# A change to a kernel

A Trainium2 kernel in Tile. Each change is traced through the code before it is run; then its result is given, and at the end why.

## The inputs

From the reference program:

~~~python
kernel_name = 'mk_adj_ffn_d1_adj_256_b60fc5'
~~~

The reference program's inputs, by name, type and shape:

~~~text
x: float32 [4096, 256]
adj: float32 [4096, 4096]
L0_gnn_neigh_W: float32 [256, 256]
L0_gnn_lin_W: float32 [256, 512]
L0_ffn_ln1_w: float32 [256]
L0_ffn_ln2_w: float32 [256]
L0_ffn_wq: float32 [256, 256]
L0_ffn_wk: float32 [128, 256]
L0_ffn_wv: float32 [128, 256]
L0_ffn_wo: float32 [256, 256]
L0_ffn_router_w: float32 [8, 256]
L0_ffn_w1: float32 [8, 682, 256]
L0_ffn_w2: float32 [8, 256, 682]
L0_ffn_w3: float32 [8, 682, 256]
~~~

## The kernel

This version passes the check below. Parts that the changes do not touch are left out, as marked.

~~~python
from contextlib import ExitStack
from itertools import cycle
import concourse.bass as bass
import concourse.tile as tile
from concourse import mybir
from concourse.masks import make_identity, make_causal_mask
from concourse._compat import with_exitstack
F32 = mybir.dt.float32
I32 = mybir.dt.int32
SP = mybir.EngineType.SP
AF = mybir.ActivationFunctionType
ALU = mybir.AluOpType
AX = mybir.AxisListType
PSUM = bass.MemoryType.PSUM
P = 128
N = 4096
C = 256
NB = 8
TB = 4
NH, NKV, HD = 4, 2, 64
HEAD_ORDER = (0, 2, 1, 3)
NE = 8
HID = 682
NF = 5
TAIL = HID - NF * P
T0 = 64
ORDER = (3, 0, 4, 1, 5, 2, 6, 7)
W13 = 2 * NF * P + P
EPS_LN = 1e-5
EPS_RMS = 1e-6
LIMIT = 60.0
GR = 256
SM = 128
# ... lines 34 to 40 stand in the diff
TURNS = list(range(ALONE)) + [
    g for _, g in sorted(
        ((g - first + 0.5) / (end - first), g)
        for first, end in ((ALONE, NW - LAST), (NW, NM)) for g in range(first, end)
    )
] + list(range(NW - LAST, NW)) + list(range(NM, NG))
PADS = 512 + SM
REG = N + SM
ROW = C + 1 + NE
@with_exitstack
def fast_kernel(
    ctx: ExitStack,
    tc: tile.TileContext,
    x: bass.AP,
    adj: bass.AP,
    neigh_w: bass.AP,
    lin_t: bass.AP,
# ... lines 58 to 70 left out
):
    nc = tc.nc
    ctx.enter_context(tc.manual_schedule())
    const = ctx.enter_context(tc.tile_pool(name="const", bufs=1))
# ... lines 75 to 82 left out
    ones = const.tile([P, P], F32, name="ones")
    nc.gpsimd.memset(ones, 1.0)
# ... lines 85 to 87 left out
    lists = tc.dram_tile([NE * REG + SM, ROW], F32, name="lists")
    acc_dram = tc.dram_tile([N + SM, C], F32, name="acc_dram")
# ... lines 90 to 102 left out
    cos_l = const.tile([P, TB, HD // 2], F32, name="cos_l")
    sin_l = const.tile([P, TB, HD // 2], F32, name="sin_l")
# ... lines 105 to 112 left out
    qT = [
# ... lines 114 to 122 left out
    def stats(pool, b, tiles=range(TB)):
# ... lines 124 to 139 left out
    vv = [kvp.tile([P, TB, NKV * HD], F32, name=f"vv{b}") for b in range(NB)]
    def ratio(pool, b):
        r = pool.tile([P, TB, 1], F32, tag="ratio", name=f"ratio_{b}")
        nc.vector.reciprocal(r, both[b])
        nc.vector.tensor_mul(r, r, rstd[b])
        return r
    def rotated(pool, b, t, hT, pj, ro, r2, cs, sn, unscale):
# ... lines 147 to 154 left out
        qk = pj[:, 0:QK].rearrange("p (h s d) -> p h s d", s=2, d=HD // 2)
        nc.vector.tensor_mul(
            ro.rearrange("p h s d -> p (h s) d"), qk.rearrange("p h s d -> p (h s) d"),
            cs.to_broadcast([P, 12, HD // 2]),
        )
        for s in range(2):
            nc.vector.tensor_mul(
                r2[:, :, s, :], qk[:, :, 1 - s, :], sn.to_broadcast([P, 6, HD // 2])
# ... lines 163 to 173 left out
    def heads(pool, b, t, hT, ro, sq, tr):
# ... lines 175 to 184 left out
        nc.scalar.copy(qT[b][:, :, t * P : (t + 1) * P], trf[:, 0:2, :])
        nc.scalar.copy(kT[b][:, t * P : (t + 1) * P], trf[:, 2, :])
        nc.scalar.copy(vv[b][:, t, :], trf[:, 3, :])
    with (
        tc.tile_pool(name="gw", bufs=1) as gw,
        tc.tile_pool(name="adjs", bufs=3) as adjs,
        tc.tile_pool(name="gs", bufs=1) as gs,
        tc.tile_pool(name="gx", bufs=2) as gx,
        tc.tile_pool(name="g_tr", bufs=2, space=PSUM) as p_tr,
        tc.tile_pool(name="g_pj", bufs=2, space=PSUM) as p_pj,
        tc.tile_pool(name="g_acc0", bufs=2, space=PSUM) as p_acc0,
        tc.tile_pool(name="g_acc1", bufs=2, space=PSUM) as p_acc1,
    ):
# ... lines 198 to 207 left out
        wn_sb, l2_sb = qT[4][:, :, 0:C], qT[5][:, :, 0:C]
# ... lines 209 to 211 left out
        l1_sb = qT[6][:, :, 0:C]
# ... lines 213 to 219 left out
        def load_tables(b):
            for k, table, last_sb in (("cos", cos, cos_l), ("sin", sin, sin_l)):
                t = last_sb
                if b < NB - 1:
                    t = gx.tile([P, TB, HD // 2], F32, tag=k, name=f"{k}_{b}", bufs=1)
# ... lines 225 to 228 left out
        def load_rest():
# ... lines 230 to 235 left out
            for j in range(2):
                nc.sync.dma_start(wo_sb[j * HD : (j + 1) * HD], wo_h[j])
# ... lines 238 to 240 left out
        def scale_rest():
            for c in range(2):
                for at, end, ln in (
                    (0, QK, ln1_sb), (QK, QK + NE, ln2_sb), (QK + NE, 512 + NE, ln1_sb)
                ):
                    w = wqkv_sb[:, c, at:end]
                    nc.scalar.activation(w, w, AF.Copy, scale=ln[:, c : c + 1])
        def turn_wo():
            transposed_wo = qT[5][:, :, 0:C]
# ... lines 250 to 255 left out
            nc.scalar.copy(transposed_wo, tr.rearrange("p c j i -> p c (j i)"))
        def router_wo():
            transposed_wo = qT[5][:, :, 0:C]
# ... lines 259 to 265 left out
            nc.scalar.copy(
                router_sb[:, :, 0:NE], ps[:, 0 : 2 * NE].rearrange("p (j e) -> p j e", j=2)
            )
        def fold():
            for c in range(2):
# ... lines 271 to 276 left out
                nc.scalar.copy(m_sb[:, c, :], pm[:, :C])
# ... lines 278 to 286 left out
        AT = {number: divmod(n, 2) for n, (number, _, _) in enumerate(BY_BANK)}
        def transposed(src, dst):
            for h in range(2):
# ... lines 290 to 294 left out
                nc.scalar.copy(dst[:, :, cols], tr.rearrange("p c t i -> p c (t i)"))
# ... lines 296 to 307 left out
        def turned_x(b):
            turned[b] = qT[b % 4]
# ... lines 310 to 318 left out
        sums_at = [
            (
                *(qT[NB - 1][:, c].rearrange("p (k i) -> p k i", k=2) for c in range(2)),
# ... lines 322 to 330 left out
        def halve(n):
            if n == NB * NB:
                return
            a = blocks.pop(n)
# ... lines 335 to 351 left out
            if jb == NB - 1:
                ends = all_s[:, :, 0, :]
                nc.gpsimd.tensor_add(ends, ends, all_s[:, :, 1, :])
                nc.gpsimd.tensor_add(ends[:, 0], ends[:, 0], ends[:, 1])
        def features(b):
            fT = turned.pop(b)
            for t in range(TB if b + 1 < NB else 0):
                normed_x(b + 1, t)
            for h in range(2):
                pj = p_pj.tile([P, 2, C], F32, tag="pj", name=f"pf_{b}_{h}")
                for t in range(2):
                    for c in range(2):
                        at = (2 * h + t) * P
                        nc.tensor.matmul(
                            pj[:, t, :], fT[:, c, at : at + P], l1_sb[:, c, :],
# ... lines 367 to 370 left out
        def aggregate(b, steps):
            acc = [
                pool.tile([P, 2, 2 * P], F32, tag="acc", name=f"acc_{b}_{k}")
                for k, pool in enumerate((p_acc0, p_acc0, p_acc1, p_acc1))
            ]
            p = {number: acc[bank][:, at, :] for number, (bank, at) in AT.items()}
            u2 = u4 = neighbours[1][:, 0]
            u3 = neighbours[1][:, 1]
            for jb in range(NB):
                if b:
                    halve(b * NB + jb + 1)
                m = halves_of.pop(b * NB + jb)
                if jb == 0 and b:
                    load_tables(b - 1)
                for i, (number, left, right) in enumerate(
                    BY_BANK if jb in (0, NB - 1) else PRODUCTS
                ):
                    bank, at = AT[number]
                    for k in range(2):
                        nc.tensor.matmul(
                            acc[bank][:, at, :], g[jb][:, right, k, :], m[left][:, k, :],
                            start=(jb == 0 and k == 0 and at == 0),
                            stop=(jb == NB - 1 and k == 1),
                            skip_group_check=True,
                        )
                    if i == 3:
                        if jb == NB - 1:
                            nc.scalar.copy(u2, p[1])
# ... lines 399 to 403 left out
                for step in steps.get((jb, "end"), ()):
# ... lines 405 to 410 left out
        def finish(b):
            made = {}
            def sums():
                tr = p_tr.tile([P, 2, 2, P], F32, tag="tr", name=f"degT_{b}")
                for t in range(TB):
                    nc.tensor.matmul(
                        tr[32 * t : 32 * (t + 1), 0, 0, :], ones[:, 0:32],
                        all_s[:, t // 2, 0, t % 2 * P : (t % 2 + 1) * P],
                        start=True, stop=True, skip_group_check=True, tile_position=(0, 32 * t),
                    )
                made["degT"] = gx.tile([P, P], F32, tag="degT", name=f"degs_{b}", bufs=1)
                nc.scalar.copy(made["degT"], tr[:, 0, 0, :])
            def degrees():
# ... lines 424 to 429 left out
                nc.vector.reciprocal(deg, deg)
# ... lines 431 to 446 left out
            return sums, degrees, linear
        def qkv(b):
# ... lines 449 to 462 left out
            def turn():
                made["hT"] = qT[b]
# ... lines 465 to 467 left out
            def rotate(t):
                pj = p_pj.tile([P, 512], F32, tag="pj", name=f"pq_{b}_{t}")
                ro, r2 = (
                    gx.tile([P, 6, 2, HD // 2], F32, tag=tag, name=f"{tag}_{b}_{t}", bufs=n)
# ... lines 472 to 478 left out
            def turn_heads(t):
                tr = p_tr.tile([P, 2, 2, P], F32, tag="tr", name=f"trq_{b}_{t}")
                heads(gx, b, t, made["hT"], *made.pop(t), tr)
# ... lines 482 to 508 left out
        for jb in range(NB):
# ... lines 510 to 514 left out
            if jb + 3 < NB:
                steps[jb, "end"] = [lambda b=jb + 3: turned_x(b)]
# ... lines 517 to 521 left out
        for b in range(NB):
            sums, degrees, linear = finish(b)
            if b:
                steps = {0: behind, (0, "end"): at_end}
                *amid, behind = qkv(b - 1)
                for jb, fs in enumerate(amid):
                    steps[jb + 1] = fs
            steps[NB - 1, "end"] = [sums]
            aggregate(b, steps)
            at_end = [degrees, linear]
        for step in (*behind, *at_end):
            step()
        load_tables(NB - 1)
    with (
        tc.tile_pool(name="sp", bufs=1) as sp,
        tc.tile_pool(name="eg", bufs=1) as eg,
        tc.tile_pool(name="ex", bufs=2) as ex,
        tc.tile_pool(name="ax", bufs=2) as ax,
        tc.tile_pool(name="a_sc0", bufs=1, space=PSUM) as p_sc0,
        tc.tile_pool(name="a_sc1", bufs=1, space=PSUM) as p_sc1,
        tc.tile_pool(name="a_sc2", bufs=1, space=PSUM) as p_sc2,
# ... lines 543 to 553 stand in the diff
            w = 512 - off
            ps = next(p_sc).tile([P, 2, 512], F32, tag="sc", name=f"sc_{b}_{p}_{s}")
            for j in range(2):
                hd = slice(j * HD, (j + 1) * HD)
                nc.tensor.matmul(
                    ps[:, j, :w], kT[sb][hd, i * P : (i + 1) * P], qT[b][hd, p, off:],
                    start=True, stop=True,
                )
            at = next(places) * 1024
            pt = pt_all[:, at : at + 1024].rearrange("p (j i) -> p j i", j=2)
            nc.scalar.activation(pt[:, :, :w], ps[:, :, :w], AF.Exp, scale=HD ** -0.5)
            if sb == b:
                nc.gpsimd.affine_select(
                    out=pt[:, :, 0:P], in_=pt[:, :, 0:P], pattern=[[0, 2], [1, P]],
                    compare_op=ALU.is_ge, fill=0.0, base=0, channel_multiplier=-1,
                )
            probs[b, p, s] = pt
        def totals(b, p, s):
# ... lines 572 to 578 stand in the diff
            before = probs[b, p, 0] if s == 1 and b else sums[b, p]
            nc.vector.tensor_add(
                sums[b, p][:, :, off:], before[:, :, off:], pt[:, :, : 512 - off]
            )
        def values(b, p, s):
            sb, i = divmod(s, TB)
            off = i * P if sb == b else 0
            pt = probs.pop((b, p, s))
            if s == 0:
                accs[b, p] = p_y.tile([P, 512], F32, tag="y", name=f"ya_{b}_{p}")
            for j in range(2):
                hd = slice(j * HD, (j + 1) * HD)
                nc.tensor.matmul(
                    accs[b, p][hd, off:], vv[sb][:, i, hd], pt[:, j, : 512 - off],
                    start=(s == 0), stop=(s == TB * b + TB - 1),
                )
# ... lines 595 to 612 stand in the diff
                normed(row[:, t, 0:C], b, t, rstd[b][:, t])
            flats[b] = row
        def project(b, h):
            x2 = flats[b][:, 2 * h : 2 * h + 2, 0:C]
            ps = p_ms.tile([P, 2, C], F32, tag="ms", name=f"po_{b}_{h}")
            for t in range(2):
                for c in range(2):
                    nc.tensor.matmul(
                        ps[:, t, :], ys[b, c][:, (2 * h + t) * P : (2 * h + t + 1) * P],
                        wo_sb[:, c, :], start=(c == 0), stop=(c == 1),
                    )
            nc.vector.tensor_add(x2, x2, ps)
        def residual(b):
            nc.gpsimd.tensor_add(res[b], res[b], flats[b][:, :, 0:C])
            put = nc.sync.dma_start(acc_blocks[b], res[b])
            if b == ORDER[-1]:
                free(put, "first sums", "the tokens of the first groups are others")
                join(put, "last x")
        def squared(b, h):
            if h == 0:
                squares[b] = ax.tile([P, TB, 1], F32, tag="ss", name=f"ss_{b}")
            for t in range(2 * h, 2 * h + 2):
                nc.scalar.activation(
                    qT[b][:, 0, 0:C], flats[b][:, t, 0:C], AF.Square, accum_out=squares[b][:, t]
                )
            if h == 1:
                power(squares[b], squares[b], 1.0 / C, EPS_RMS)
        def small(tag, b, n=NE):
            return ax.tile([P, TB, n], F32, tag=tag, name=f"{tag}_{b}")
        def over(v):
            return v.to_broadcast([P, TB, NE])
        def logits(b):
            ps = p_ms.tile([P, P], F32, tag="ms", name=f"lgT_{b}")
            for c in range(2):
                for t in range(TB):
                    nc.tensor.matmul(
                        ps[32 * t : 32 * (t + 1), :], router_sb[:, c, :],
                        ys[b, c][:, t * P : (t + 1) * P],
                        start=(c == 0), stop=(c == 1), skip_group_check=True,
                        tile_position=(0, 32 * t),
                    )
            lgT = ax.tile([P, P], F32, tag="lgT", name=f"lgs_{b}", bufs=1)
            nc.scalar.copy(lgT, ps)
            picks[b] = lgT
        def weigh(b):
            ri, lgT = squares.pop(b), picks[b]
            lg = p_ms.tile([P, TB, 32], F32, tag="ms", name=f"lg_{b}")
# ... lines 660 to 666 left out
            picks[b] = ri, pr
        def choose(b):
            pr = picks[b][1]
# ... lines 670 to 672 left out
            nc.vector.reciprocal(tot, tot)
# ... lines 674 to 694 left out
            den = small("r_den", b, 1)
            nc.vector.scalar_tensor_tensor(den, m1, 1e-9, m2, op0=ALU.add, op1=ALU.add)
            nc.vector.reciprocal(den, den)
            took = small("r_took", b)
            nc.vector.tensor_add(took, oh1, oh2)
            chosen[b] = oh1, oh2, m1, m2, den, took
        def place(b):
            row = flats[b]
            oh1, oh2, m1, m2, den, took = chosen.pop(b)
            k = ORDER.index(b)
            pl = p_ms.tile([P, 2, TB, NE], F32, tag="ms", name=f"pl_{b}")
            for i, w in ((0, tri), (1, ones)):
# ... lines 707 to 710 left out
            counts = ax.tile([P, 2, TB, NE], F32, tag="r_counts", name=f"counts_{b}", bufs=1)
            nc.vector.tensor_copy(counts, pl)
            place = small("r_place", b)
            nc.vector.tensor_copy(place[:, 0, :], run[k])
            for t in range(TB):
                to = run[k + 1] if t == TB - 1 else place[:, t + 1, :]
                nc.vector.tensor_add(to, place[:, t, :], counts[:, 1, t, :])
            nc.vector.tensor_add(place, place, counts[:, 0])
            slots = ax.tile([P, 2, TB, 1], I32, tag="r_slots", name=f"slots_{b}")
            for i, oh in ((0, oh1), (1, oh2)):
                at = small("r_cand", b)
                nc.vector.tensor_mul(at, oh, place)
                sl = small(f"r_sl{i}", b, 1)
                nc.vector.tensor_reduce(sl, at, AX.X, ALU.add)
# ... lines 725 to 728 left out
            nc.vector.tensor_mul(row[:, :, C + 1 : ROW], oh1, over(den))
            chosen[b] = slots
        def scaled(b, t):
            row = flats[b]
            x2 = row[:, t, 0:C]
            nc.gpsimd.tensor_scalar(x2, x2, picks[b][0][:, t], None, op0=ALU.mult)
# ... lines 735 to 742 left out
        gap = ax.tile([P, 1], F32, name="gap", bufs=1)
        def scatter(b, t, k):
            nc.gpsimd.memset(gap, 0.0)
            put = nc.gpsimd.indirect_dma_start(
                out=lists[:, :],
                out_offset=bass.IndirectOffsetOnAxis(ap=chosen[b][:, k, t, :], axis=0),
                in_=flats[b][:, t, :], in_offset=None,
            )
            free(put, "rows", "no two rows have the same place")
            join(put, "rows")
            if b == ORDER[-1]:
                free(put, "first reads", "the rows of the first groups are others")
                join(put, "late writes")
        hTs = [eg.tile([P, NF + 1, GR], F32, name=f"hT{n}") for n in range(2)]
        for t in hTs:
            nc.gpsimd.memset(t[:, NF, :], 0.0)
        def after(b):
            return [
                [None, lambda: inputs(b)],
                [None],
                [lambda: project(b, 0)],
                [lambda: project(b, 1)],
                [lambda: logits(b), lambda: squared(b, 0)],
                [None, lambda: squared(b, 1), lambda: residual(b)],
                [lambda: weigh(b)],
                [None],
                [None, lambda: choose(b)],
                [None, lambda: scaled(b, 0)],
                [None, lambda: scaled(b, 1)],
                [lambda: place(b), lambda: scaled(b, 2)],
                [None, lambda: scaled(b, 3), lambda: scatter(b, 0, 0)],
                [None, lambda: scatter(b, 0, 1), lambda: scatter(b, 1, 0)],
                [None, lambda: scatter(b, 1, 1), lambda: scatter(b, 2, 0)],
                [None, lambda: scatter(b, 2, 1), lambda: scatter(b, 3, 0)],
                [None, lambda: scatter(b, 3, 1)],
            ]
        def last_qkv():
            b, made = NB - 1, {}
            def scales():
                stats(ax, b)
# ... lines 783 to 785 left out
            def norm():
                made["h0"] = ax.tile([P, TB, ROW], F32, tag="row", name="h0_l")
                for t in range(TB):
                    normed(made["h0"][:, t, 0:C], b, t, both[b][:, t])
                made["ratio"] = ratio(ax, b)
                made["hT"] = qT[b]
            def turned(h):
                tr = p_ms.tile([P, 2, 2, P], F32, tag="ms", name=f"tr_l{h}")
# ... lines 794 to 798 left out
                nc.scalar.copy(
# ... lines 800 to 802 left out
            def rotate(t):
                pj = p_ms.tile([P, 512], F32, tag="ms", name=f"pq_l{t}")
                room = hTs[t % 2]
                ro, r2 = (
                    room.rearrange("p k i -> p (k i)")[:, k : k + 384].rearrange(
                        "p (h s d) -> p h s d", s=2, d=HD // 2
# ... lines 809 to 811 left out
                made[t] = ro, rotated(
                    ax, b, t, made["hT"], pj, ro, r2,
                    cos_l[:, t, None, :], sin_l[:, t, None, :], made["ratio"],
                )
            def turn_heads(t):
                tr = p_ms.tile([P, 2, 2, P], F32, tag="ms", name=f"trq_l{t}")
                heads(ax, b, t, made["hT"], *made.pop(t), tr)
# ... lines 819 to 827 left out
        def guard():
            six = {}
            def first():
                tn = p_ms.tile([P, 2, 2, P], F32, tag="ms", name="tn")
                nc.tensor.transpose(tn[0:6, 0, 0, :], norms, ident)
                six["top"] = ax.tile([6, 1], F32, tag="top", name="top", bufs=1)
                nc.vector.tensor_reduce(six["top"], tn[0:6, 0, 0, :], AX.X, ALU.max)
            def second():
                tn = p_ms.tile([P, 2, 2, P], F32, tag="ms", name="tn2")
                nc.tensor.transpose(tn[0:1, 0, 0, 0:6], six["top"], ident[0:6, 0:6])
                top = ax.tile([1, 6], F32, tag="six", name="six", bufs=1)
                nc.vector.tensor_copy(top, tn[0:1, 0, 0, 0:6])
                qk2 = ax.tile([1, 2, 2], F32, tag="qk2", name="qk2", bufs=1)
                nc.vector.tensor_mul(
                    qk2, top[:, 0:4].rearrange("o (p j) -> o p j", j=2),
                    top[:, None, 4:6].to_broadcast([1, 2, 2]),
                )
                most = ax.tile([1, 1], F32, tag="most", name="most", bufs=1)
                nc.vector.tensor_reduce(most, qk2.rearrange("o p j -> o (p j)"), AX.X, ALU.max)
                nc.vector.tensor_scalar(most, most, 64.0 * LIMIT * LIMIT, None, op0=ALU.is_le)
                nc.vector.tensor_scalar(
# ... lines 849 to 855 stand in the diff
            pad[:, C : C + 1].bitcast(I32), pattern=[[0, 1]], base=N, channel_multiplier=1
        )
        nc.sync.dma_start(lists[NE * REG :, :], pad)
        def step_iota(name, n, first, step):
            t = eg.tile([P, n], F32, name=name)
            nc.gpsimd.iota(
                t, pattern=[[step, n]], base=first, channel_multiplier=0,
                allow_small_or_imprecise_dtypes=True,
            )
            return t
        limits = {size: step_iota(f"limits{size}", N // size, 0, size) for size in (GR, SM)}
        groups = step_iota("groups", NG - NW, 0, 1)
        starts = {size: step_iota(f"starts{size}", NG - NW, 0, size) for size in (GR, SM)}
        base = eg.tile([P, NE + 1], F32, name="base")
        nc.gpsimd.iota(
            base, pattern=[[REG, NE + 1]], base=0, channel_multiplier=0,
            allow_small_or_imprecise_dtypes=True,
# ... lines 873 to 876 left out
        def make_table(b, whole, g0, n):
            size = GR if whole else SM
# ... lines 879 to 885 left out
            nc.vector.tensor_tensor(
                more, left[:, :, None].to_broadcast([P, NE, most]),
                limits[size][:, None, :].to_broadcast([P, NE, most]), op=ALU.is_gt,
# ... lines 889 to 892 left out
            ends = eg.tile([P, NE], F32, tag="ends", name="ends" + k)
            nc.vector.tensor_tensor_scan(
                ends, ones[:, 0:NE], ngf, 0.0, op0=ALU.mult, op1=ALU.add
            )
            past = eg.tile([P, n, NE], F32, tag="past", name="past" + k)
            nc.vector.tensor_tensor(
                past, ends[:, None, :].to_broadcast([P, n, NE]),
                groups[:, 0:n, None].to_broadcast([P, n, NE]), op=ALU.is_le,
# ... lines 901 to 909 left out
            nc.vector.tensor_mul(skips, past, skip[:, None, :].to_broadcast([P, n, NE]))
# ... lines 911 to 927 left out
            if whole:
                nc.vector.tensor_scalar_min(ends, ends, float(n))
                nc.vector.tensor_sub(left[:, 1:NE], ends[:, 1:NE], ends[:, 0 : NE - 1])
                nc.vector.tensor_copy(left[:, 0:1], ends[:, 0:1])
# ... lines 932 to 934 left out
            else:
                rest = eg.tile([1, 1], F32, name="rest")
                nc.vector.tensor_scalar(
                    rest, ends[0:1, NE - 1 : NE], float(n - RARE), None, op0=ALU.is_gt
                )
                nc.vector.tensor_max(rest, rest, too_large)
                nc.vector.tensor_copy(left_over, rest)
# ... lines 942 to 948 left out
        def write_pads():
            for e in range(NE):
                at = entry(pads_at[0:1, e : e + 1], e * REG + N - 512)
                put = nc.sync.dma_start(
                    lists[bass.ds(at, PADS), :].rearrange("(k p) c -> p k c", p=P),
                    pad[:, None, :].to_broadcast([P, PADS // P, ROW]),
                )
                free(put, "first reads", "the rows of the first groups come before the list's end")
                join(put, "late writes")
                free(put, "pads", "each is past the end of another list")
# ... lines 959 to 966 left out
        for n in range(2):
            at = n * (2 * W13 + W2)
            at13 += (pt_all[:, at : at + 2 * W13],)
            at2 += (pt_all[:, at + 2 * W13 : at + 2 * W13 + W2],)
        w13s = [a.rearrange("p (c w) -> p c w", c=2) for a in at13]
        w2s = [a.rearrange("p (k c) -> p k c", k=NF + 1) for a in at2]
        rows, hidden_of, inputs_of, expert_of = {}, {}, {}, {}
        def halves(i):
            return HALF if i < NW else 1
        def load13(k):
            i = TURNS[k]
            expert_of[i] = entry(table[0:1, 1, i : i + 1], NE - 1)
            nc.sync.dma_start(
                w13s[k % 5], w13[bass.ds(expert_of[i], 1)].rearrange("o p c w -> p (o c) w")
            )
        def load2(k):
            i = TURNS[k]
            nc.sync.dma_start(
                w2s[k % 5],
                w2[bass.ds(expert_of.pop(i), 1)].rearrange("o p k c -> p (o k) c"),
            )
        def load_rows(k):
# ... lines 989 to 995 stand in the diff
            if i < NA:
                free(get, "late writes", "the rows of the first groups are whole by then")
                join(get, "first reads")
            rows[i] = r
        def prepare(k, pool=p_y, tag="y"):
            i = TURNS[k]
            n = halves(i)
            tr = pool.tile([P, 2, n, P], F32, tag=tag, name=f"tx_{i}")
            for h in range(n):
                for c in range(2):
                    nc.tensor.transpose(
                        tr[:, c, h, :], rows[i][:, h, c * P : (c + 1) * P], ident
                    )
            xT = ex.tile([P, 2, n * P], F32, tag="xT", name=f"xT_{i}")
            for c in range(2):
                nc.scalar.activation(
# ... lines 1012 to 1017 left out
        def split(k, hT):
# ... lines 1019 to 1027 left out
            for n, s in enumerate(("S1", "S2", "S4")):
                m[s] = kT[first + n][:, 0 : 3 * P].rearrange("p (j i) -> p j i", j=3)
            for n, s in enumerate(("T1", "T2", "T4")):
# ... lines 1031 to 1041 left out
        def seven_products(k):
            i = TURNS[k]
            m = parts_of.pop(k)
            HC = C // 2
            banks = [
                pool.tile([P, 4, HC], F32, tag=tag, name=f"ye_{i}_{tag}")
                for pool, tag in ((p_y, "y"), (p_ms, "ms"))
# ... lines 1049 to 1053 left out
            ):
                n = len(p)
                p[number] = banks[n // 4][:, n % 4, :]
                for j in range(3):
                    nc.tensor.matmul(
                        p[number], m[left][:, j, :], m[right][:, j, :],
                        start=(n % 4 == 0 and j == 0), stop=(j == 2), skip_group_check=True,
# ... lines 1061 to 1064 left out
            nc.scalar.copy(u2, p[1])
# ... lines 1066 to 1073 left out
        def hidden(k, step=None, behind=None):
            i = TURNS[k]
            n = halves(i) * P
            w13_sb, xT = w13s[k % 5], inputs_of.pop(i)
            hT = hTs[k % 2][:, :, 0:n]
            free_bank = k >= SEVEN[0]
            for q in range(0, NF + 1, 2):
                ps = next(p_sc).tile([P, 2, 2, GR], F32, tag="sc", name=f"h_{i}_{q}")
# ... lines 1082 to 1089 left out
                si = ax.tile([P, 2, n], F32, tag="rden", name=f"si_{i}_{q}")
# ... lines 1091 to 1102 left out
            if behind is not None and free_bank:
                prepare(behind, p_ms, "ms")
# ... lines 1105 to 1107 left out
        def combine(k):
# ... lines 1109 to 1111 left out
            hT = hidden_of.pop(i)
            r = rows.pop(i)
            pick = ex.tile([P, n, NE], F32, tag="pick", name=f"pick_{i}")
            nc.vector.tensor_mul(
                pick, r[:, 0:n, C + 1 : ROW], mine[:, i : i + 1, :].to_broadcast([P, n, NE])
            )
            gt = ex.tile([P, n, 1], F32, tag="gt", name=f"gt_{i}")
            nc.vector.tensor_reduce(gt, pick, AX.X, ALU.add)
            y = ax.tile([P, HALF, C], F32, tag="yT1", name=f"y_{i}")
# ... lines 1121 to 1124 left out
            else:
                ps = [
                    pool.tile([P, HALF, C], F32, tag=tag, name=f"ye_{i}_{tag}")
                    for pool, tag in ((p_ms, "ms"), (p_y, "y"))[0 if last else 1 :]
# ... lines 1129 to 1138 left out
            for h in range(n):
# ... lines 1140 to 1149 left out
                at = bass.IndirectOffsetOnAxis(ap=r[:, h, C : C + 1].bitcast(I32), axis=0)
                nc.gpsimd.memset(gap, 0.0)
                put = nc.gpsimd.indirect_dma_start(
                    out=(acc_dram if k < NM - LAST else out)[:, :],
                    out_offset=at,
# ... lines 1155 to 1160 left out
                if i < NA:
                    free(put, "last x", "the tokens of the first groups are others")
                    join(put, "first sums")
# ... lines 1164 to 1174 left out
            load_rows(3)
        runs = [(b, p, s) for b in ORDER for p in range(2) for s in range(0, TB * b + TB, TB)]
        later, taken = {}, set()
        def at(n, steps):
            for fs in steps:
                if fs[0] is None:
                    fs = fs[1:]
                else:
                    while n in taken:
                        n += 1
                    taken.add(n)
                later.setdefault(n, []).extend(fs)
                n += 1
            return n
        def place_for_steps(n):
            for f in later.pop(n, []):
# ... lines 1191 to 1205 stand in the diff
            scores(*runs[0][:2], i)
        for n, (b, p, s) in enumerate(runs):
            ahead = TB if s == TB * b else TB // 2
            for i in range(ahead):
                totals(b, p, s + i)
            if n + 1 < len(runs):
                for i in range(TB):
                    scores(*runs[n + 1][:2], runs[n + 1][2] + i)
            place_for_steps(2 * n)
            for i in range(ahead, TB):
                totals(b, p, s + i)
            for i in range(TB):
                values(b, p, s + i)
# ... lines 1219 to 1225 stand in the diff
        def step():
            for f in next(rest, []):
                f()
        load13(2)
        load2(2)
        load13(3)
        load2(3)
        load13(4)
        for k in range(NM):
            if k == NM - 1:
                between = iter([lambda: None, lambda: combine(k - 1)])
            hidden(
                k, step if k < NM - 1 else lambda: next(between)(),
                k + 1 if k + 1 < NM else None,
            )
            step()
# ... lines 1242 to 1266 left out
):
    nc = tc.nc
    const = ctx.enter_context(tc.tile_pool(name="y_const", bufs=1))
    sb = ctx.enter_context(tc.tile_pool(name="y_sb", bufs=2))
    p_h = ctx.enter_context(tc.tile_pool(name="y_h", bufs=4, space=PSUM))
    p_y = ctx.enter_context(tc.tile_pool(name="y_y", bufs=2, space=PSUM))
# ... lines 1273 to 1275 left out
    tiles = const.tile([P, N // P], F32, name="y_tiles")
# ... lines 1277 to 1281 left out
    ys, numbers = [], []
# ... lines 1283 to 1289 left out
    for i in range(RARE):
        at = entry(table[0:1, 0, i : i + 1], NE * REG)
        r = sb.tile([P, ROW], F32, tag="r", name=f"y_rows_{i}")
        nc.sync.dma_start(r, lists[bass.ds(at, P), :])
# ... lines 1294 to 1326 left out
        for q in range(NF + 1):
            rows = slice(0, P) if q < NF else slice(T0, T0 + TAIL)
            nc.tensor.matmul(
                ps, hT[rows, q, :], w2_sb[rows, q, :], start=(q == 0), stop=(q == NF)
            )
        pick = sb.tile([P, NE], F32, tag="pick", name=f"y_pick_{i}")
        nc.vector.tensor_mul(pick, r[:, C + 1 : ROW], mine[:, i, :])
# ... lines 1334 to 1337 left out
        ys.append(y)
# ... lines 1339 to 1343 left out
    for t in range(N // P):
        ps = p_y.tile([P, C], F32, tag="y", name=f"y_add_{t}")
        for i in range(RARE):
# ... lines 1347 to 1350 left out
            nc.tensor.matmul(ps, mask, ys[i], start=(i == 0), stop=(i == RARE - 1))
# ... lines 1352 to 1373 left out
):
    nc = tc.nc
    const = ctx.enter_context(tc.tile_pool(name="z_const", bufs=1))
# ... lines 1377 to 1392 left out
    qT = [const.tile([P, 2, 512], F32, name=f"z_qT{b}") for b in range(NB)]
# ... lines 1394 to 1397 left out
    def layernorm_stats(pool, b):
# ... lines 1399 to 1404 left out
        nc.vector.reciprocal(mv[b][:, :, 1:2], sd)
# ... lines 1406 to 1410 left out
    def rms_scale(pool, src, b):
# ... lines 1412 to 1418 left out
        nc.vector.reciprocal(ri, rr)
# ... lines 1420 to 1423 left out
    vv = [kvp.tile([P, TB, NKV * HD], F32, name=f"z_vv{b}") for b in range(NB)]
    with (
        tc.tile_pool(name="z_gw", bufs=1) as gw,
        tc.tile_pool(name="z_adjs", bufs=4) as adjs,
        tc.tile_pool(name="z_gx", bufs=2) as gx,
        tc.tile_pool(name="z_g_acc", bufs=4, space=PSUM) as p_acc,
        tc.tile_pool(name="z_g_tr", bufs=2, space=PSUM) as p_tr,
        tc.tile_pool(name="z_g_pj", bufs=2, space=PSUM) as p_pj,
    ):
# ... lines 1433 to 1446 left out
        cos_sb = gw.tile([P, NB * TB, HD // 2], F32, name="z_cos_sb")
        nc.scalar.dma_start(cos_sb, cos.rearrange("(t p) d -> p t d", p=P))
        sin_sb = gw.tile([P, NB * TB, HD // 2], F32, name="z_sin_sb")
# ... lines 1450 to 1463 left out
        def transposed(src, dst, scale):
            for h in range(2):
# ... lines 1466 to 1472 left out
                if scale is None:
                    nc.scalar.copy(dst[:, :, cols], tr.rearrange("p c t i -> p c (t i)"))
# ... lines 1475 to 1480 left out
        def features(b):
# ... lines 1482 to 1488 left out
            for t in range(TB):
# ... lines 1490 to 1495 left out
                nc.scalar.copy(g[b][:, t, 0:C], pj[:, 0:C])
                nc.vector.tensor_add(res[b][:, t, :], res[b][:, t, :], pj[:, C : 2 * C])
        def aggregate(b):
# ... lines 1499 to 1509 left out
            for t in range(TB):
                deg = gx.tile([P, 2], F32, tag="deg", name=f"z_deg_{b}_{t}", bufs=4)
                nc.vector.tensor_scalar_add(deg[:, 0:1], acc[t][:, C : C + 1], 1.0)
                nc.vector.reciprocal(deg[:, 1:2], deg[:, 0:1])
# ... lines 1514 to 1517 left out
        def qkv(b):
# ... lines 1519 to 1529 left out
            for t in range(TB):
# ... lines 1531 to 1536 left out
                nc.scalar.copy(vv[b][:, t, :], pj[:, 384:512])
                qk = pj[:, 0:384].rearrange("p (h s d) -> p h s d", s=2, d=HD // 2)
                cs = cos_sb[:, b * TB + t, None, :]
                sn = sin_sb[:, b * TB + t, None, :]
                ro = gx.tile([P, 6, 2, HD // 2], F32, tag="ro", name=f"z_ro_{b}_{t}")
                r2 = gx.tile([P, 6, 2, HD // 2], F32, tag="r2", name=f"z_r2_{b}_{t}")
                nc.vector.tensor_mul(
                    ro.rearrange("p h s d -> p (h s) d"),
                    qk.rearrange("p h s d -> p (h s) d"),
                    cs.to_broadcast([P, 12, HD // 2]),
                )
                for s in range(2):
                    nc.vector.tensor_mul(
                        r2[:, :, s, :], qk[:, :, 1 - s, :], sn.to_broadcast([P, 6, HD // 2])
# ... lines 1551 to 1558 left out
                nc.scalar.copy(qT[b][:, :, t * P : (t + 1) * P], trf[:, 0:2, :])
# ... lines 1560 to 1567 left out
    with (
        tc.tile_pool(name="z_sp", bufs=4) as sp,
        tc.tile_pool(name="z_ax", bufs=2) as ax,
        tc.tile_pool(name="z_a_sc", bufs=3, space=PSUM) as p_sc,
        tc.tile_pool(name="z_a_tr", bufs=2, space=PSUM) as p_tr,
        tc.tile_pool(name="z_a_av", bufs=2, space=PSUM) as p_av,
        tc.tile_pool(name="z_a_ms", bufs=1, space=PSUM) as p_ms,
    ):
        probs, dens, avs, ys, flats = {}, {}, {}, {}, {}
        n_copies = [0]
        def scores(t, p):
            b, tt = divmod(t, TB)
            if p == 0:
                dens[t] = ax.tile([P, NH], F32, tag="den", name=f"z_den_{t}", bufs=3)
            s_sb = [sp.tile([P, N], F32, tag="s", name=f"z_s_{t}_{p}_{j}") for j in range(2)]
            mx = [ax.tile([P, NB + 2], F32, tag=f"mx{j}", name=f"z_mx_{t}_{p}_{j}") for j in range(2)]
            n = 0
            for sb in range(b + 1):
                w = 512 if sb < b else (tt + 1) * P
                pss = []
                for j in range(2):
                    ps = p_sc.tile([P, 512], F32, tag="sc", name=f"z_sc_{t}_{p}_{j}_{sb}")
                    hd = slice(j * HD, (j + 1) * HD)
                    nc.tensor.matmul(
                        ps[:, :w], qT[b][hd, p, tt * P : (tt + 1) * P], kT[sb][hd, :w],
# ... lines 1593 to 1596 left out
                for j in range(2):
                    if whole:
                        nc.vector.tensor_scalar(
                            s_sb[j][:, sb * 512 : sb * 512 + whole], pss[j][:, :whole],
                            HD ** -0.5, None, op0=ALU.mult, op1=ALU.max,
                            accum_out=mx[j][:, n : n + 1],
                        )
                    if sb == b:
                        diag = s_sb[j][:, t * P : (t + 1) * P]
                        nc.vector.scalar_tensor_tensor(
                            diag, pss[j][:, whole:w], HD ** -0.5, mask,
# ... lines 1608 to 1612 left out
            for j in range(2):
                neg = ax.tile([P, 1], F32, tag=f"neg{j}", name=f"z_neg_{t}_{p}_{j}")
                nc.vector.tensor_reduce(neg, mx[j][:, : n + 1], AX.X, ALU.max, negate=True)
                h = p + 2 * j
                nc.scalar.activation(
                    s_sb[j][:, : (t + 1) * P], s_sb[j][:, : (t + 1) * P], AF.Exp,
                    bias=neg, accum_out=dens[t][:, h : h + 1],
                )
            probs[t, p] = s_sb
        def values(t, p):
            b, tt = divmod(t, TB)
            if p == 0:
                avs[t] = p_av.tile([P, NH, HD], F32, tag="av", name=f"z_av_{t}")
            s_sb = probs.pop((t, p))
            units = [(j, sb) for j in range(2) for sb in range(b + 1)]
            pts = {}
            def transposes(u):
                j, sb = u
                k = TB if sb < b else tt + 1
                tr = p_tr.tile([P, TB, P], F32, tag="tr", name=f"z_trp_{t}_{p}_{j}_{sb}")
                for i in range(k):
                    s = sb * TB + i
                    nc.tensor.transpose(tr[:, i, :], s_sb[j][:, s * P : (s + 1) * P], ident)
                pt = ax.tile([P, TB, P], F32, tag="pt", name=f"z_pt_{t}_{p}_{j}_{sb}", bufs=3)
                if n_copies[0] % 5 < 3:
                    nc.scalar.copy(pt[:, :k, :], tr[:, :k, :])
                else:
                    nc.vector.tensor_copy(pt[:, :k, :], tr[:, :k, :])
                n_copies[0] += 1
                pts[u] = pt
            def products(u):
                j, sb = u
                pt = pts.pop(u)
                for i in range(TB if sb < b else tt + 1):
                    s = sb * TB + i
                    nc.tensor.matmul(
                        avs[t][:, p + 2 * j, :], pt[:, i, :],
                        vv[sb][:, i, j * HD : (j + 1) * HD],
                        start=(s == 0), stop=(s == t),
                    )
            transposes(units[0])
            for n, u in enumerate(units):
                if n + 1 < len(units):
                    transposes(units[n + 1])
                products(u)
            if p == 1:
                if tt == 0:
                    ys[b] = ax.tile([P, TB, NH, HD], F32, tag="y", name=f"z_y_{b}", bufs=1)
                rden = ax.tile([P, NH, 1], F32, tag="rden", name=f"z_rden_{t}")
                nc.vector.reciprocal(rden, dens.pop(t)[:, :, None])
                nc.vector.tensor_mul(
                    ys[b][:, tt], avs.pop(t), rden.to_broadcast([P, NH, HD])
                )
        def project(b):
            y = ys.pop(b).rearrange("p t h d -> p t (h d)")
            x2 = ax.tile([P, TB, C], F32, tag="x2", name=f"z_x2_{b}", bufs=1)
            for t in range(TB):
                layernorm(x2[:, t, :], b, t)
            for h in range(2):
# ... lines 1672 to 1677 left out
                yT = ax.tile([P, 2, 2, P], F32, tag="pt", name=f"z_yT_{b}_{h}", bufs=3)
                nc.scalar.copy(yT, tr)
                ps = p_ms.tile([P, 2, C], F32, tag="ms", name=f"z_po_{b}_{h}")
# ... lines 1681 to 1690 left out
            ri = rms_scale(ax, x2, b)
# ... lines 1692 to 1695 left out
            flats[b] = x2
        def route(b):
            x2 = flats.pop(b)
            flatT = qT[b]
# ... lines 1700 to 1712 left out
            lg = p_ms.tile([P, TB, NE], F32, tag="ms", name=f"z_lg_{b}")
# ... lines 1714 to 1719 left out
            def small(tag, n=NE):
                return ax.tile([P, TB, n], F32, tag=tag, name=f"z_{tag}_{b}", bufs=1)
            def over(v):
                return v.to_broadcast([P, TB, NE])
# ... lines 1724 to 1730 left out
            nc.vector.reciprocal(tot, tot)
# ... lines 1732 to 1748 left out
            den = small("r_den", 1)
            nc.vector.scalar_tensor_tensor(den, m1, 1e-9, m2, op0=ALU.add, op1=ALU.add)
            nc.vector.reciprocal(den, den)
# ... lines 1752 to 1754 left out
            nc.vector.tensor_mul(gate[b], oh1, over(den))
# ... lines 1756 to 1758 left out
        for n, (t, p) in enumerate(units):
            if n + 1 < len(units):
                scores(*units[n + 1])
            values(t, p)
            for f, b in later.pop(n, []):
# ... lines 1764 to 1771 left out
    with (
        tc.tile_pool(name="z_ew", bufs=2) as ew,
        tc.tile_pool(name="z_ex", bufs=2) as ex,
        tc.tile_pool(name="z_e_h", bufs=6, space=PSUM) as p_h,
        tc.tile_pool(name="z_e_y", bufs=2, space=PSUM) as p_y,
    ):
# ... lines 1778 to 1784 left out
        def hidden(e, b):
            w13_sb = weights[e][0]
            hT = ex.tile([P, NF + 1, 512], F32, tag="hT", name=f"z_hT_{e}_{b}")
            def product(m):
                ps = p_h.tile([P, 512], F32, tag="h", name=f"z_h_{e}_{b}_{m}")
                for c in range(2):
                    nc.tensor.matmul(
                        ps, w13_sb[:, c, m * P : (m + 1) * P], qT[b][:, c, :],
# ... lines 1793 to 1795 left out
            for k in range(NF):
                h1 = product(2 * k)
                h3 = product(2 * k + 1)
                si = ex.tile([P, 512], F32, tag="si", name=f"z_si_{e}_{b}_{k}", bufs=3)
# ... lines 1800 to 1802 left out
            si = ex.tile([P, 512], F32, tag="si", name=f"z_si_{e}_{b}_t", bufs=3)
# ... lines 1804 to 1808 left out
        def combine(e, b, hT):
            w2_sb = weights[e][1]
            for h in range(2):
                ps = p_y.tile([P, 2, C], F32, tag="y", name=f"z_ye_{e}_{b}_{h}")
                for t in range(2):
                    cols = slice((2 * h + t) * P, (2 * h + t + 1) * P)
                    for k in range(NF + 1):
                        rows = slice(0, P) if k < NF else slice(T0, T0 + TAIL)
                        nc.tensor.matmul(
                            ps[:, t, :], hT[rows, k, cols], w2_sb[rows, k, :],
# ... lines 1819 to 1829 left out
        before = None
# ... lines 1831 to 1854 left out
def _rope_tables():
    import numpy as np
    inv_freq = 1.0 / 10000.0 ** (np.arange(0, HD, 2, dtype=np.float32) / HD)
    freqs = np.outer(np.arange(N, dtype=np.float32), inv_freq)
    return np.cos(freqs).astype(np.float32), np.sin(freqs).astype(np.float32)
def _layout(i):
# ... lines 1861 to 1863 left out
    wq = i["L0_ffn_wq"].reshape(NH, HD, C)[list(HEAD_ORDER)].reshape(NH * HD, C)
# ... lines 1865 to 1895 left out
def kernel(**inputs):
# ... lines 1897 to 1902 left out
    for name, a in _layout(inputs).items():
# ... lines 1904 to 1915 left out
~~~

## The check

Each version is built for the chip and then run in the instruction-level simulator with its race detector on. The run must end, and the outputs must be finite and agree with the reference within bounds. A version can fail by a data race, a semaphore race, a deadlock, NaN or inf, wrong values, a read of memory that it has not written, or a refusal by the build. The simulator fills memory that was never written with NaN and refuses most reads of bytes that still belong to an earlier tile. Tile gives a tile its slot at its first write; tiles of one tag take their slots in the order in which the code first writes them, while other ready work may be reordered; a deadlock over slots is found when the kernel is built. The race detector takes semaphore waits and drains, with what follows from them, as order. Queue order serves between TensorE's matmuls and transposes, except in the row-tile case below; on another engine it does not order a compute instruction's write after an earlier compute instruction's read, whatever the distance. It also counts as data races, when nothing orders them, two engines on one PSUM bank and 32-partition quadrant, reads included; two matmuls from different row tiles of one tiling mode into one bank and quadrant; and two Pool instructions in which different Q7 cores both read or both write the same 16 partitions, the cores being counted from each operand's start partition. A wait on an engine's compute instruction covers its earlier compute instructions. Most reads of SBUF or PSUM bytes last written under another tensor's name are refused, padding included.

## Change 1, to the kernel above

~~~diff
--- before.py
+++ after.py
@@ -34,7 +34,7 @@
 NA = -((NE * (GR - 1) - 2 * (N - 512)) // GR)
 NW = -((NE * (GR - 1) - 2 * N) // GR)
 NG = NW + (2 * N - NW * GR + NE * (SM - 1)) // SM
-ALONE = 9
+ALONE = 10
 LAST = 5
 RARE = 4
 NM = NG - RARE
@@ -543,11 +543,19 @@
         tc.tile_pool(name="a_y", bufs=1, space=PSUM) as p_y,
         tc.tile_pool(name="a_ms", bufs=1, space=PSUM) as p_ms,
     ):
+        HALF = GR // P
         pt_all = sp.tile([P, 9 * 1024], F32, name="pt_all")
         places = cycle(range(9))
         p_sc = cycle((p_sc0, p_sc2, p_sc1))
-        probs, sums, accs, ys, flats, chosen, squares, picks = ({} for _ in range(8))
+        probs, sums, accs, ys, flats, chosen, squares, picks, narrows = ({} for _ in range(9))
         puts = []
+        sum_all = ax.tile([P, 2 * 1024], F32, name="sum_all", bufs=1)
+        rows_all = ex.tile([P, 5 * HALF * ROW], F32, name="rows_all", bufs=1)
+        sum_rooms = [
+            room.rearrange("p (j i) -> p j i", j=2)
+            for room in (sum_all[:, 0:1024], rows_all[:, 0:1024], sum_all[:, 1024:2048])
+        ]
+        inverses = tc.dram_tile([2, NH, 512], F32, name="inverses")
         def scores(b, p, s):
             sb, i = divmod(s, TB)
             off = i * P if sb == b else 0
@@ -572,7 +580,7 @@
             off = max(s - TB * b, 0) * P
             pt = probs[b, p, s]
             if s == 0:
-                sums[b, p] = ax.tile([P, 2, 512], F32, tag="sum", name=f"sum_{b}_{p}")
+                sums[b, p] = sum_rooms[(2 * ORDER.index(b) + p) % 3]
                 if b == 0:
                     nc.vector.tensor_copy(sums[b, p], pt)
                 return
@@ -595,18 +603,42 @@
         def unload(b, p):
             ys[b, p] = ax.tile([P, 512], F32, tag=f"yT{p}", name=f"yT_{b}_{p}")
             nc.scalar.copy(ys[b, p], accs.pop((b, p)))
-        def normalize(b, p):
-            den = p_ms.tile([P, 512], F32, tag="ms", name=f"dn_{b}_{p}")
-            total = sums.pop((b, p))
-            for j in range(2):
-                nc.tensor.matmul(
-                    den[j * HD : (j + 1) * HD, :], ones[:, 0:HD], total[:, j, :],
-                    start=True, stop=True,
-                )
-            rden = ax.tile([P, 512], F32, tag="rden", name=f"rden_{b}_{p}")
-            nc.scalar.copy(rden, den)
-            nc.vector.reciprocal(rden, rden)
-            nc.vector.tensor_mul(ys[b, p], ys[b, p], rden)
+        def denominators(b):
+            den = p_ms.tile([P, 512], F32, tag="ms", name=f"dn_{b}")
+            for p in range(2):
+                total = sums.pop((b, p))
+                for j in range(2):
+                    h = 2 * p + j
+                    nc.tensor.matmul(
+                        den[32 * h : 32 * (h + 1), :], ones[:, 0:32], total[:, j, :],
+                        start=True, stop=True, skip_group_check=True, tile_position=(0, 32 * h),
+                    )
+            dens = ax.tile([P, 512], F32, tag="rden", name=f"dens_{b}")
+            nc.scalar.copy(dens, den)
+            narrow = ax.tile([P, 16], F32, tag="narrow", name=f"narrow_{b}")
+            for h in range(NH):
+                nc.sync.dma_start(
+                    narrow[32 * h : 32 * (h + 1), :],
+                    dens[32 * h : 32 * h + 1, :].rearrange("o (k i) -> o k i", i=16),
+                )
+            narrows[b] = narrow
+        def inverted(b):
+            narrow = narrows.pop(b)
+            nc.vector.reciprocal(narrow, narrow)
+            at = ORDER.index(b) % 2
+            nc.sync.dma_start(
+                inverses[at].rearrange("h (k i) -> (h k) i", i=16), narrow
+            )
+            for p in range(2):
+                for j in range(2):
+                    h = 2 * p + j
+                    nc.sync.dma_start(
+                        qT[b][j * HD : (j + 1) * HD, p, :],
+                        inverses[at, h : h + 1, :].to_broadcast([HD, 512]),
+                    )
+        def normalize(b):
+            for p in range(2):
+                nc.vector.tensor_mul(ys[b, p], ys[b, p], qT[b][:, p, :])
         def inputs(b):
             row = ax.tile([P, TB, ROW], F32, tag="row", name=f"row_{b}")
             for t in range(TB):
@@ -849,7 +881,6 @@
                     too_large, most, -2.0, 2.0, op0=ALU.mult, op1=ALU.add
                 )
             return [first], [None], [second]
-        HALF = GR // P
         pad = eg.tile([P, ROW], F32, name="pad")
         nc.gpsimd.memset(pad, 0.0)
         nc.gpsimd.iota(
@@ -989,7 +1020,8 @@
             i = TURNS[k]
             n = halves(i)
             at = entry(table[0:1, 0, i : i + 1], NE * REG - (GR if i < NW else 0))
-            r = ex.tile([P, HALF, ROW], F32, tag="rows", name=f"rows_{i}", bufs=5)
+            r = rows_all[:, k % 5 * HALF * ROW : (k % 5 + 1) * HALF * ROW]
+            r = r.rearrange("p (h c) -> p h c", h=HALF)
             get = nc.sync.dma_start(
                 r[:, 0:n, :], lists[bass.ds(at, n * P), :].rearrange("(h p) c -> p h c", p=P)
             )
@@ -1191,15 +1223,14 @@
                 f()
         ends = {}
         for n, (b, p, s) in enumerate(runs[:-1]):
-            if s == TB * b:
-                ends[b, p] = at(2 * n + 3, [[lambda b=b, p=p: normalize(b, p)]])
+            if s == TB * b and p:
+                ends[b] = at(2 * n + 3, [[lambda b=b: denominators(b)]])
+                at(ends[b] + 1, [[None, lambda b=b: inverted(b)]])
+                at(ends[b] + 3, [[None, lambda b=b: normalize(b)]])
         at(0, last_qkv())
         end = 0
         for b in ORDER[:-1]:
-            start = max(ends[b, 1] + 2, end - 4)
-            while any(start - 2 < place <= start + 4 for place in ends.values()):
-                start += 1
-            end = at(start, after(b))
+            end = at(max(ends[b] + 2, end - 4), after(b))
         at(end, [[None, begin_experts]])
         at(2 * len(runs) - 2, [[lambda: prepare(0, p_ms, "ms")]])
         for i in range(TB):
@@ -1219,7 +1250,11 @@
             if s == TB * b:
                 unload(b, p)
             place_for_steps(2 * n + 1)
-        rest = [[lambda: normalize(ORDER[-1], 1)]] + after(ORDER[-1]) + [
+        nothing = [lambda: None]
+        rest = [
+            [lambda: denominators(ORDER[-1])], nothing, [lambda: inverted(ORDER[-1])], nothing,
+            [lambda: inputs(ORDER[-1])], [lambda: normalize(ORDER[-1])],
+        ] + after(ORDER[-1])[1:] + [
             [lambda: make_table(NB, True, NA, NW - NA)], [lambda: make_table(NB, False, NW, NG - NW)],
         ]
         rest = iter([fs for fs in ([f for f in fs if f] for fs in rest) if fs])
~~~

### Trace

1. Inventory, in the diff's order.
 - `ALONE` goes from 9 to 10, which reorders `TURNS`.
 - `HALF` moves up. New names are `narrows`, `sum_all` [128, 2048], `rows_all` [128, 5*HALF*ROW], three `sum_rooms` views and the DRAM tile `inverses` [2, 4, 512].
 - `totals`: `sums[b, p]` becomes a room instead of a tile of tag "sum".
 - `normalize(b, p)` becomes `denominators(b)`, `inverted(b)` and `normalize(b)`. They touch one "ms" bank, tag "rden", new tag "narrow", `inverses` and `qT[b]`.
 - The later `HALF` line goes.
 - `load_rows`: `r` becomes a slice of `rows_all`.
 - The placing loop and `rest` are rewritten.

2. Sizes. HALF = 256/128 = 2 and ROW = 256+1+8 = 265, so a rows slot is 530 floats and `rows_all` is 2650. The old form was 5 tiles of 530, the same. The old "sum" tag was 2 x 1024 floats and `sum_all` is 2048, also the same. The only growth is "narrow", 2 x 64 bytes before padding. Space is no concern.

3. Can a room be overwritten before it is summed? The room is `(2 * ORDER.index(b) + p) % 3`, so use m collides with use m+3. Runs: (3,0) is n=0..3, (3,1) n=4..7, (0,0) n=8, (0,1) n=9, (4,0) n=10..14, (4,1) n=15..19.
 - (3,0) is m=0, room 0. The next user is (0,1), m=3, whose `totals` begin at n=9.
 - `denominators(3)` goes to 2*7+3 = 17, the place at the end of n=8. It comes first in program order, by one run.
 - (0,0) is m=2; (4,1), m=5, starts at n=15; `denominators(0)` is at 21, in n=10.
 - (4,0) is m=4; (1,1), m=7, starts at n=22; `denominators(4)` is at 41, in n=20.
 - These places are claimed before `last_qkv` and `after`, so nothing pushes them back. DVE's write after TensorE's read is within one tile, where Tile adds the wait.

4. Is a room fully written before it is read? For b=0, `tensor_copy(sums[b, p], pt)` writes all 1024 at s=0. For other b, s=1 has off = max(1-4b, 0)*P = 0, so the add writes all of it. Later adds write suffixes. Every byte is written first.

5. Room 1 is `rows_all[:, 0:1024]`, that is slot 0 and most of slot 1 (530..1060). Its last user is m=13, block 6 with p=1. Block 7 has m=14 and 15, rooms 2 and 0, both in `sum_all`. `denominators(6)` is at 2*55+3 = 113. Row loads come from `begin_experts`, placed after `after(6)`: start 116, 17 steps, end 133. They are later in program order and in the same named tile, so the write-after-read is tracked and no foreign name is read.

6. Row slots by k % 5: loading k+5 overwrites slot k. Pool rotation formerly guarded this; now it is the overlap within `rows_all` against readers `r[:, h, ...]`, pick and transposes. In the visible calls, `free(get, "late writes", ...)` concerns list writes, not these readers. Slots with n=1 are written and read over `0:n` only.

7. The new matmuls: out `den[32 * h : 32 * (h + 1), :]`, 512 fp32 = one bank, M=32, K=128, `tile_position=(0, 32 * h)`. Each h is a different quadrant, so each `start=True` clears only its own. The Trainium skill's PSUM page says a first matmul clears the bank on the quadrants written, and that column tiles may share a bank. All four have row tile 0, so the row-tile race does not arise. The ACT copy reads all 128 written partitions.

8. The narrow copy: destination `narrow[32h:32h+32, :]` is [32, 16]; source is [1, 32, 16] on one SBUF partition. Both name 512 elements in the same order. The source's later steps stay within the row, which the Trainium skill's SBUF rule on partitions requires. Is the extra unit dimension accepted by the builder? No printed line settles it; the Trainium skill does not say. The risk stays open, and equal counts favour acceptance.

9. Meaning: partition 32h+k, column i holds column 16k+i of head h. `"h (k i) -> (h k) i"` writes it back in that layout, 128 x 16. The broadcast puts row h = 2p+j on partitions j*64.. of `qT[b][:, p, :]`, [64, 512] on both sides. `accs[b, p][hd]` has head j in the same partitions. The product is right; the denominators are positive sums of exponentials.

10. Is `qT[b]` still needed? Scores of block b are all issued before its last run ends, and `inverted(b)` comes later; TensorE reads against the DMA write are tracked. `squared(b, ...)` then overwrites `qT[b][:, 0, 0:C]`, after `normalize(b)` reads it. For block 3: ends = 18, `inverted` 19, `inputs` 20, `normalize` 21, `project` not before 22. Generally `project` is at least ends+4 and `normalize` is ends+3. In `rest`, `normalize` directly precedes `after(...)[1:]`, whose first real step is `project(b, 0)`.

11. `inverses[at]` alternates by block index. Write, four reads and the rewrite two blocks later are accesses to one DRAM tile in program order, with completion waits from Tile. These DMAs on the sync queue need such waits, since queue order does not serve; the dependency supplies them.

12. Slot deadlocks? "yT0" has 2 slots: `ys[4, 0]` needs `ys[3, 0]` finished. Logits of block 3 are near 24, before `unload(4, 0)` ahead of place 29, unless `last_qkv` crowds those places. The old schedule was more crowded (two normalizations a block). Block 0's logits are near 37, before `unload(1, 0)` ahead of 43. Block 4's are near 51, before place 59; block 6's near 120 raise no issue. "row" overlaps only a tail of one block with the head of the next, by `end - 4`. "rden" and "narrow" have two slots and short lives. The single "ms" slot is written and copied within the same step.

13. `ALONE` and `rest`: NA=21, NW=25, NG=46, NM=42. `rest` drops its empty steps: before 1+15+2 = 18, now 6+14+2 = 22. The first narrow group, 25, moves from turn 9 to turn 10 because 0.5/17 < 0.5/10. `make_table(NB, False, ...)` must precede its loads. The step calls inside `hidden` and the loads in the loop are left out. Four more steps against one more turn agrees with four calls a turn, the visible `step()` among them, though that rate is not shown.

14. Weighing. No ordering, initialization or value fault emerged. The riskiest new access is the broadcast into `qT[b]`, closed by all scores of b preceding `inverted(b)` and by `at(ends[b] + 3, ...)` preceding `project`. The open points are the unit dimension of the narrow copy, which would be a build refusal, and the unseen step rate. The forecast is a pass.

Verdict before the run: it passes the check (chance of passing: 77 in 100).

### Result

The version passed the check. It also gave the right result on a Trainium2 chip.

## Why change 1 passed

A near version deadlocked:

~~~text
DeadlockException: Deadlock detected!
Tile si_1_0_6918 (needed by I-6919, InstActivation from kernel.py::1126) is waiting for a slot of tag 'rden' of pool 'ax' (bufs=2); all of that tag's slots are held by rden_7_0_6894, rden_7_1_6895.
Tile ye_0_y_6969 (needed by I-6970, InstMatmult from kernel.py::1168) is waiting for a slot of tag 'y' of pool 'a_y' (bufs=1); all of that tag's slots are held by tx_2_6921.
If the tiles on a line above must be live at the same time, raise bufs= for their tag or give some of them another tag.
  line 1950, in kernel: with _tile.TileContext(nc) as tc:
~~~

From that version to this one:

~~~diff
--- before.py
+++ after.py
@@ -35,5 +35,5 @@
 NW = -((NE * (GR - 1) - 2 * N) // GR)
 NG = NW + (2 * N - NW * GR + NE * (SM - 1)) // SM
-ALONE = 9
+ALONE = 10
 LAST = 5
 RARE = 4
@@ -630,17 +630,14 @@
                 inverses[at].rearrange("h (k i) -> (h k) i", i=16), narrow
             )
-            narrows[b] = [
-                ax.tile([P, 512], F32, tag="rden", name=f"rden_{b}_{p}") for p in range(2)
-            ]
             for p in range(2):
                 for j in range(2):
                     h = 2 * p + j
                     nc.sync.dma_start(
-                        narrows[b][p][j * HD : (j + 1) * HD, :],
+                        qT[b][j * HD : (j + 1) * HD, p, :],
                         inverses[at, h : h + 1, :].to_broadcast([HD, 512]),
                     )
         def normalize(b):
-            for p, rden in enumerate(narrows.pop(b)):
-                nc.vector.tensor_mul(ys[b, p], ys[b, p], rden)
+            for p in range(2):
+                nc.vector.tensor_mul(ys[b, p], ys[b, p], qT[b][:, p, :])
         def inputs(b):
             row = ax.tile([P, TB, ROW], F32, tag="row", name=f"row_{b}")
~~~

The change could most easily have broken on tag `rden` of pool `ax`, which has two slots and which `hidden` also uses: `si = ax.tile([P, 2, n], F32, tag="rden", ...)`. For block 7, `rest` runs among the first expert groups, and `inverted`, a `nothing` step and `inputs` come before `normalize`.

In the near version `inverted` made two `rden` tiles, written by the broadcast DMAs and read only in `normalize`. Its message says all slots were held by `rden_7_0_6894` and `rden_7_1_6895` while `si_1_0_6918` waited. Their release needs the later `normalize`, which likely sits behind that `si` write in program order. The second line, `ye_0_y_6969` waiting on `tx_2_6921`, likely follows from the same stall.

Here the DMAs write `qT[b][j * HD : (j + 1) * HD, p, :]` and `normalize` reads `qT[b][:, p, :]`, so nothing of `rden` lives across steps. Only `dens_7` takes a slot, and the four narrow DMAs issued in the same step release it. `qT[b]` is free by then, because all scores of block b are issued earlier. The deciding rule is slot allocation at the first write, from the check and the message, under `tc.manual_schedule()`, which keeps each engine's instructions in the order written.

The trace in hindsight. The forecast was right. Step 10 decided it: scores of b precede `inverted(b)`, and `normalize` at `ends[b] + 3` precedes `project` at `ends[b] + 4` or later. Step 12 closed the slots with "short lives", which is true of `dens` and `narrow`, but it never named `si`, which shares `rden`, and so missed the near risk. Recounted: places 17, 21, 41 and 113, 133 for `begin_experts`, and 18 against 22 steps in `rest`. The result settles the unit dimension of step 8. The row-slot readers of step 6 and the step rate of step 13 rested partly on left-out lines, the rate on a guess; this version passed with both.

To carry over. When a change moves a pool tile's last reader into a later step, list every other user of its tag that is first written in between, and compare the tiles then alive with `bufs`.
